# A change to a kernel

A Trainium2 kernel in raw Bass. Each change is traced through the code before it is run; then its result is given, and at the end why.

## The inputs

From the reference program:

~~~python
kernel_name = 'mk_gnn_preln_d2_gnn_r8_d794e8'
~~~

The reference program's inputs, by name, type and shape:

~~~text
x: float32 [6250, 128]
src: int32 [206250]
dst: int32 [206250]
edge_attr_64: float32 [206250, 64]
L0_gnn_Wl: float32 [128, 128]
L0_gnn_bl: float32 [128]
L0_gnn_Wr: float32 [128, 128]
L0_gnn_br: float32 [128]
L0_gnn_We: float32 [64, 128]
L0_gnn_att: float32 [4, 32]
L0_gnn_bias_out: float32 [128]
L0_gnn_gn_weight: float32 [128]
L0_gnn_gn_bias: float32 [128]
L0_gnn_gn_mean_scale: float32 [128]
L1_gnn_W: float32 [128, 128]
L1_gnn_att_src: float32 [8, 16]
L1_gnn_att_dst: float32 [8, 16]
L1_gnn_bias: float32 [128]
~~~

## The kernel

This version passes the check below. Parts that the changes do not touch are left out, as marked.

~~~python
from contextlib import ExitStack
import concourse.bass as bass
from concourse import mybir
F32 = mybir.dt.float32
I32 = mybir.dt.int32
BF16 = mybir.dt.bfloat16
U16 = mybir.dt.uint16
ALU = mybir.AluOpType
ACT = mybir.ActivationFunctionType
AX = mybir.AxisListType.X
DVE, PE, SPE, POOL = mybir.EngineType.DVE, mybir.EngineType.PE, mybir.EngineType.SP, mybir.EngineType.Pool
P = 128
NODES = 6250
EDGES = 206250
D = 128
DE = 64
WINDOWS = -(-NODES // P)
NP = WINDOWS * P
LASTW = NODES - (WINDOWS - 1) * P
GS = 3
# ... lines 21 to 23 left out
NG = 5
G = NG * GS
RING = 3
# ... lines 27 to 29 left out
KC = -(-(BATCHES + 2) * NG // P)
# ... lines 31 to 35 left out
SLOPE = 0.2
EPS = 1e-5
SLOTS = 16
CH = 7
CHUNKS = WINDOWS // CH
QUAD = 4
QUADS = -(-WINDOWS // QUAD)
AHEAD = 5
TRIO = [(0, 1, 2, 3), (4, 5, 6, 7), (8, 9, 10, 11, 12)]
ROOTS = {4: 0, 8: 1}
LAG = 6
# ... lines 47 to 52 stand in the diff
assert CHUNKS * CH == WINDOWS
class Names:
    pass
def bc(ap, *shape):
    return ap.to_broadcast(list(shape))
def settle(eng):
    eng.nop(nofuse=True)
class Kit:
    def __init__(self, nc, ctx):
        self.nc, self.ctx, self.used, self.live, self.spent = nc, ctx, {}, [], []
    def own(self, name):
        self.used[name] = self.used.get(name, 0) + 1
        return name if self.used[name] == 1 else f"{name}_{self.used[name]}"
    def sb(self, name, shape, dt=F32, ctx=None):
        return (ctx or self.ctx).enter_context(self.nc.sbuf_tensor(self.own(name), shape, dt))
    def ps(self, name, shape, dt=F32, ctx=None):
        return (ctx or self.ctx).enter_context(self.nc.psum_tensor(self.own(name), shape, dt))
    def sem(self, name, ctx=None, lasting=False):
        handle = self.nc.alloc_semaphore(name=self.own(name))
        if not lasting:
            self.live.append(handle)
        return handle
# ... lines 75 to 84 left out
def constants(nc, kit, t):
    made = kit.sem("c_made")
    sel = kit.sem("c_sel")
    with nc.Block() as block:
        @block.gpsimd
        def _(pool):
            pool.memset(t.ident[:, :], 0.0).then_inc(made, 1)
            pool.memset(t.ones[:, :], 1.0).then_inc(made, 1)
            pool.iota(t.iota_i[:, :], [[1, P]], base=0, channel_multiplier=0).then_inc(made, 1)
            pool.memset(t.valid[:, :], 0.0).then_inc(made, 1)
            pool.wait_ge(made, 4)
            pool.memset(t.valid[0:LASTW, :], 1.0).then_inc(sel, 1)
            pool.affine_select(out=t.ident[:, :], in_=t.ident[:, :], compare_op=ALU.not_equal, fill=1.0,
                               base=0, pattern=[[-1, P]], channel_multiplier=1).then_inc(sel, 1)
            pool.tensor_copy(t.iota[:, :], t.iota_i[:, :]).then_inc(sel, 1)
            pool.wait_ge(sel, 3)
def prepare(nc, kit, io, t, lay):
    H, C, R, RW = lay.H, lay.C, lay.R, lay.RW
    with ExitStack() as ctx:
        def sb(name, shape, dt=F32):
            return kit.sb(name, shape, dt, ctx)
# ... lines 106 to 126 left out
        sums = sb("sums", [P, 2, KC, GS])
# ... lines 128 to 138 left out
        stage = sb("stage", [P, WINDOWS, RW])
# ... lines 140 to 143 left out
        loaded, numbered, vec = kit.sem("t_loaded"), kit.sem("t_numbered"), kit.sem("t_vec")
# ... lines 145 to 154 left out
        made, staged, kept, stored = kit.sem("p_made"), kit.sem("p_staged"), kit.sem("p_kept"), kit.sem("p_stored", lasting=True)
# ... lines 156 to 160 left out
        block = ctx.enter_context(nc.Block())
# ... lines 162 to 170 left out
        def _(pool):
            pool.iota(group_no[:, :], [[1, GROUPS]], base=0, channel_multiplier=0).then_inc(numbered, 1)
            pool.iota(step_no_i[:, :], [[P, KC]], base=0, channel_multiplier=1).then_inc(numbered, 1)
            for c in range(KC):
                pool.wait_ge(vec, COUNTED[c] + 1)
                pool.indirect_dma_start(dstr[:, c, :], None, io.dst_rows,
                                        bass.IndirectOffsetOnAxis(group_i[:, c:c + 1], 0)).then_inc(rows_dst[c], 16)
            for a, b in STORES:
                pool.wait_ge(staged, b)
                pool.dma_start(lay.table[a * P:b * P, :].rearrange("(w p) d -> p w d", p=P), stage[:, a:b, :]).then_inc(stored, 16)
            pool.wait_ge(stored, 16 * len(STORES))
        @block.sync
        def _(sp):
# ... lines 184 to 225 left out
        def _(dve):
            n, m = [0], [0]
            def step(ins, wait=True):
                n[0] += 1
                ins.then_inc(vec, 1)
                if wait:
                    dve.wait_ge(vec, n[0])
# ... lines 233 to 258 left out
            def make_weights():
                dve.wait_ge(weights_in, 16 * 6)
                att_h = att[:, :].rearrange("p (h c) -> p h c", h=H)
                for to, rows, heads in ((both, P, 2), (t.we, DE + 1, 1), (bl, 1, 1)):
                    pr = prod[0:rows, 0:heads * H, :]
                    col = to[0:rows, :, C:C + 1]
                    wide = bc(att_h[0:rows].unsqueeze(1), rows, heads, H, C)
# ... lines 266 to 330 left out
        def _(act):
            def square(q):
                act.wait_ge(centred, q + 1)
                wide = (quad(q).stop - quad(q).start) * P
                act.activation(hT[:, columns(q)], xc[q % 2][:, 0:wide], ACT.Relu)
                if q >= 2:
                    act.wait_ge(var_made, quad(q - 2).stop)
                act.activation(sq[q % 2][:, 0:wide], xc[q % 2][:, 0:wide], ACT.Square).then_inc(squared, 1)
            def root(g):
                act.wait_ge(var_kept, g + 1)
                act.activation(std[:, windows_of(g)], var[:, windows_of(g)], ACT.Sqrt).then_inc(rooted, 1)
            def keep_rows(q):
                act.wait_ge(inverted, group_of(q) + 1)
                for w in quad(q):
                    act.wait_ge(staged, w + 1)
                    act.activation(lay.dst_table[:, w * RW:(w + 1) * RW], out[w % 3][:, RW:2 * RW], ACT.Copy,
                                   scale=std[:, w:w + 1]).then_inc(kept, 1)
            def keep_turned(i):
                what, c = divmod(i, KC)
                act.wait_ge(turned_ready, i + 1)
                to = (t.rel_k, t.last_k)[what][:, c * GE:(c + 1) * GE].rearrange("p (k j) -> p j k", j=GS)
                act.activation(to, turned[i % 2][:, 0:GE].rearrange("p (j k) -> p j k", j=GS), ACT.Copy).then_inc(turned_used, 1)
            for i, (a, b) in enumerate(PARTS):
                act.dma_start(xT[:, a * P:b * P], io.xT[:, a * P:b * P]).then_inc(x_in[i], 16)
            for q in range(QUADS):
                square(q)
                if q >= AHEAD:
                    keep_rows(q - AHEAD)
                if q in ROOTS:
                    root(ROOTS[q])
            for i in range(KC):
                keep_turned(i)
            root(2)
            for q in range(QUADS - AHEAD, QUADS):
                keep_rows(q)
            for i in range(KC, 2 * KC):
                keep_turned(i)
        @block.tensor
        def _(pe):
            def centre(q):
# ... lines 371 to 375 left out
                wide = (quad(q).stop - quad(q).start) * P
                pe.matmul(xc[q % 2][:, 0:wide], cent[:, :], xT[:, columns(q)], start=True, stop=True).then_inc(centred, 1)
            def variance(q):
# ... lines 379 to 381 left out
                for w in quad(q):
                    at = (w - quad(q).start) * P
                    pe.matmul(var_ps[:, w:w + 1], sq[q % 2][:, at:at + P], t.ones[:, 0:1], start=True, stop=True).then_inc(var_made, 1)
            def rows(q):
                for w in quad(q):
                    if w >= 3:
                        pe.wait_ge(staged, w - 2)
                        pe.wait_ge(kept, w - 2)
                    pe.matmul(out[w % 3][:, 0:2 * RW], hT[:, w * P:(w + 1) * P], both[:, :, :].rearrange("p h r -> p (h r)"),
                              start=True, stop=True).then_inc(made, 1)
            def turn(i):
                what, c = divmod(i, KC)
                pe.wait_ge(vec, KEYED[c] if what == 0 else FLAGGED)
# ... lines 395 to 420 left out
        self.no, self.slot, self.turn = no, slot, turn
# ... lines 422 to 427 left out
    def after(self, n=1):
# ... lines 429 to 440 left out
    for _ in range(n):
# ... lines 442 to 445 left out
def later(b, q, n, do, *more):
    at = b.after((q + n) // NG) if q + n >= NG else b
    if at.holds((q + n) % NG):
        do(at, (q + n) % NG, *more)
def edges(nc, kit, io, t, lay):
    H, C, R, RW, DW, VW = lay.H, lay.C, lay.R, lay.RW, lay.DW, lay.VW
    HG = H * G
    edge = lay.edge
    assert BATCHES % RING and NG % 2 == 1 and NG > RING and HG <= P and GS * RW <= 512 and 3 * G * HEADS <= 512
    with ExitStack() as ctx:
        def sb(name, shape, dt=F32):
            return kit.sb(f"{lay.n}_{name}", shape, dt, ctx)
        def ps(name):
            return kit.ps(f"{lay.n}_{name}", [P, 512], F32, ctx)
        def sem(name):
            return kit.sem(f"{lay.n}_{name}", ctx)
# ... lines 462 to 465 left out
        res = [sb(f"res{i}", [P, P + 1]) for i in range(RING)]
# ... lines 467 to 476 left out
        raw = sb("raw", [P, G, H])
# ... lines 478 to 481 left out
        before = sb("before", [1, 2, H, G])
# ... lines 483 to 485 left out
        fac_in, fac = sb("fac_in", [P, H]), sb("fac", [P, H])
        dif = sb("dif", [P, G, H])
        msg = [ps(f"msg{i}") for i in range(RING)]
        hotT_ps = ps("hotT_ps")
        agg = [ps("agg0"), ps("agg1")]
        mx = ps("mx")
        prob = ps("prob")
        ENDS, INITS, GAPS = P, 3 * P, 3 * P + 8
        gathered = [kit.sem(f"{lay.n}_gathered{i}", lasting=True) for i in range(4)]
        landed = sem("landed")
        resets_in = [sem(f"resets_in{i}") for i in range(RING)]
        prepared, staged = sem("prepared"), sem("staged")
        off_made, hot_made, hot_turned, hotT_made = sem("off_made"), sem("hot_made"), sem("hot_turned"), sem("hotT_made")
        msg_made, msg_added = sem("msg_made"), sem("msg_added")
        scored = sem("scored")
        if edge:
            attrs_in = [sem(f"attrs_in{i}") for i in range(NG)]
# ... lines 503 to 509 stand in the diff
        inits_taken, rescanned, top_made, top_turned = sem("inits_taken"), sem("rescanned"), sem("top_made"), sem("top_turned")
        dif_made, tops_kept, prob_made, prob_kept = sem("dif_made"), sem("tops_kept"), sem("prob_made"), sem("prob_kept")
        fac_made, rescaled = sem("fac_made"), sem("rescaled")
        val_made, agg_made, added = sem("val_made"), sem("agg_made"), sem("added")
        PREPARED = 4 + (RING + NG if edge else 0)
        ATTR = RW + H
        block = ctx.enter_context(nc.Block())
        def run(eng, batch, extra=0):
            for u in range(RING):
                batch(Batch(u, u, 0))
            with eng.Fori(1, TURNS) as r:
                for u in range(RING):
                    batch(Batch(r * RING + u, u, r))
            for no in range(TURNS * RING, BATCHES + extra):
# ... lines 524 to 528 left out
        def _(pool):
            pool.memset(chain_r[:, :, :, :], -1e3 * BIG).then_inc(prepared, 1)
            pool.memset(chain_m[:, :, :, :], -BIG).then_inc(prepared, 1)
            pool.memset(chain[:, :, :, :], -BIG).then_inc(prepared, 1)
            if edge:
                for u in range(RING):
                    pool.memset(val[u][:, :, ATTR + DE:ATTR + DE + 1], 1.0).then_inc(prepared, 1)
            def gather(group, slot, free):
                if free is not None:
                    pool.wait_ge(val_made, free)
                settle(pool)
                for j in range(GS):
                    at = (slot * GS + j) * RW
                    pool.indirect_dma_start(rows[:, at:at + RW], None, lay.table,
                                            bass.IndirectOffsetOnAxis(t.src_k[:, group * GS + j:group * GS + j + 1], 0)).then_inc(gathered[slot % 4], 16)
            def land(slot, turn):
                pool.wait_ge(gathered[slot % 4], (turn * (SLOTS // 4) + slot // 4 + 1) * GS * 16)
                pool.nop(nofuse=True).then_inc(landed, 1)
            for group in range(GROUPS):
                slot = group % SLOTS
                free = None
                if group >= SLOTS:
                    free = nc.values_load_multi_w_load_instructions(
                        t.ends[0:1, group - SLOTS:group - SLOTS + 1], engines=(POOL,), min_val=1, max_val=KP,
                        skip_runtime_bounds_check_because="one more than a step's number", bass_reorder=False)[1][0]
                gather(group, slot, free)
                if group:
                    land((group - 1) % SLOTS, (group - 1) // SLOTS)
            land((GROUPS - 1) % SLOTS, (GROUPS - 1) // SLOTS)
        @block.sync
        def _(sp):
            def load(b):
                if b.reuses:
                    sp.wait_ge(top_made, b.no - RING + 1)
                sp.dma_start(res[b.slot][0:HG, :],
                             bc(io.resets_r[bass.ds(b.no * G, G), :].unsqueeze(0), H, G, P + 1)).then_inc(resets_in[b.slot], 16)
                if edge:
                    groups = nc.values_load_multi_w_load_instructions(
                        t.groups[0:1, bass.ds(b.no * NG, NG)], engines=(SPE,), min_val=0, max_val=GROUPS,
                        skip_runtime_bounds_check_because="counts of groups")[1]
                    for q in filter(b.holds, range(NG)):
                        if b.some_before:
                            sp.wait_ge(msg_made, (b.no - 1) * NG + q + 1)
                            settle(sp)
                        sp.dma_start(attrT[q][0:DE, :], io.attrT[:, bass.ds(groups[q] * GE, GE)]).then_inc(attrs_in[q], 16)
                        if b.reuses:
                            sp.wait_ge(agg_made, (b.no - RING) * NG + q + 1)
                            settle(sp)
                        sp.dma_start(val[b.slot][:, q * GS:(q + 1) * GS, ATTR:ATTR + DE],
# ... lines 578 to 588 stand in the diff
                if b.reuses:
                    act.wait_ge(hot_made, (b.no - RING + 1) * NG)
                act.activation(place[b.slot][:, :], t.rel_k[:, bass.ds(b.no * G, G)], ACT.Copy, scale=-1.0).then_inc(staged, 1)
            def chain_resets(c):
                if c.some_before:
                    act.wait_ge(chained, 2 * c.no)
                act.activation(chain_r[0:1, 0, :, 1:G + 1], bc(t.rsum_f[0:1, bass.ds(c.no * G, G)].unsqueeze(1), 1, H, G), ACT.Copy)
                act.activation(chain_r[0:1, 1, :, G:0:-1], bc(t.rsum_b[0:1, bass.ds(c.no * G, G)].unsqueeze(1), 1, H, G),
                               ACT.Copy).then_inc(resets_kept, 1)
            def off_nodes(b, q):
                if q == 0:
                    act.wait_ge(staged, b.no + 1)
                if b.reuses:
                    act.wait_ge(agg_made, (b.no - RING) * NG + q + 1)
# ... lines 603 to 606 left out
            def one_hot(b, q):
                act.wait_ge(off_made, b.no * NG + q + 1)
                part = hot[b.slot][:, q * GS:(q + 1) * GS, :]
                act.activation(part, part, ACT.Relu, scale=-1.0, bias=t.ones[:, 0:1]).then_inc(hot_made, 1)
            def keep_turned(b, q):
                g = b.no * NG + q
                act.wait_ge(hot_turned, g + 1)
                if b.some_before or q >= RING:
                    act.wait_ge(msg_made, g + 1 - RING)
                if q == 0:
                    if b.reuses:
                        act.wait_ge(fac_made, b.no - RING + 1)
# ... lines 619 to 627 left out
            def factor(c):
# ... lines 629 to 631 left out
                act.activation(fac[:, :], fac_in[:, :], ACT.Exp, scale=hot0[c.slot][:, 0:1]).then_inc(fac_made, 1)
# ... lines 633 to 655 left out
        def _(pe):
# ... lines 657 to 664 left out
            def messages(b, q):
# ... lines 666 to 668 left out
                if edge:
                    pe.wait_ge(attrs_in[q], (b.no + 1) * 16)
                    if b.some_before or q >= RING:
                        pe.wait_ge(scored, g + 1 - RING)
                elif q == 0 and b.reuses:
                    pe.wait_ge(msg_added, b.no - RING + 1)
# ... lines 675 to 689 left out
            def turn_scores(c):
                pe.wait_ge(scored, c.ends_at() if edge else c.no + 1)
# ... lines 692 to 709 left out
            def sums(c, q):
# ... lines 711 to 752 left out
        def _(dve):
            dve.memset(t.acc[:, :], 0.0).then_inc(prepared, 1)
            if edge:
# ... lines 756 to 760 left out
                dve.tensor_copy(wide_att[:, :, :].rearrange("p (g h) c -> p g h c", h=H),
                                bc(t.att08[:, :, 0:C].unsqueeze(1), P, GS, H, C)).then_inc(spread_att, 1)
                dve.wait_ge(spread_att, 1)
            dve.wait_ge(prepared, PREPARED)
            if not edge:
                table = lay.dst_table[:, :].rearrange("p (w h) -> p w h", h=H)
                for k in range(3):
                    dve.tensor_copy(parts[:, :, k, :], (table, rest[:, 0], rest[:, 1])[k]).then_inc(split, 1)
                    if k < 2:
# ... lines 770 to 775 stand in the diff
            def needed(step):
                held[step] = nc.values_load_multi_w_load_instructions(
                    t.need[0:1, bass.ds(step, 1)], engines=(DVE,), min_val=1, max_val=GROUPS,
                    skip_runtime_bounds_check_because="clamped when made", bass_reorder=False)[1][0]
                return held[step]
            def add_rows(b, q):
# ... lines 782 to 785 left out
                part = msg[step_slot(b, q)][:, 0:GS * RW]
                dve.tensor_tensor(part, part, rows_of(need), ALU.add).then_inc(msg_added, 1)
            def messages_of(b, q):
                return msg[step_slot(b, q)][:, 0:GS * RW].rearrange("p (a r) -> p a r", r=R)
            def weigh(b, q):
                dve.wait_ge(msg_added, b.no * NG + q + 1)
                part = messages_of(b, q)[:, :, 0:C]
                dve.scalar_tensor_tensor(part, part, 0.0, wide_att[:, :, :], ALU.max, ALU.mult).then_inc(weighted, 1)
            def reduce(b, q):
                dve.wait_ge(weighted, b.no * NG + q + 1)
                if b.reuses and q == 0:
                    dve.wait_ge(dif_made, b.no - RING + 1)
                dve.tensor_reduce(score[b.slot][:, :, q * GS:(q + 1) * GS].rearrange("p h g -> p g h"),
                                  messages_of(b, q).rearrange("p (g h) r -> p g h r", h=H), AX, ALU.add).then_inc(scored, 1)
            def scores_gat(b):
# ... lines 801 to 805 left out
                for q in filter(b.holds, range(NG)):
# ... lines 807 to 810 left out
                    part = raw[:, q * GS:(q + 1) * GS, :]
                    dve.tensor_tensor(part, part, rows_of(need).rearrange("p (g h r) -> p g h r", h=H, r=R)[:, :, :, C],
                                      ALU.add).then_inc(joined, 1)
                if b.reuses:
                    dve.wait_ge(dif_made, b.no - RING + 1)
                dve.wait_ge(joined, b.ends_at())
                dve.scalar_tensor_tensor(score[b.slot][:, :, :].rearrange("p h g -> p g h"), raw[:, :, :], SLOPE, raw[:, :, :], ALU.mult, ALU.max).then_inc(scored, 1)
# ... lines 818 to 847 left out
            def chain_results(c):
# ... lines 849 to 853 left out
                dve.tensor_scalar(gap[0:1, 1, :], gap[0:1, 0, :], 0.0, same[:, 0:1], ALU.min, ALU.mult).then_inc(chained, 1)
# ... lines 855 to 868 left out
            def subtract_tops(c):
# ... lines 870 to 874 left out
                dve.tensor_tensor(val[c.slot][:, :, RW:RW + H], tops, bc(t.last_k[:, bass.ds(c.no * G, G)].unsqueeze(2), P, G, H),
                                  ALU.mult).then_inc(tops_kept, 1)
            def acc_of(win, width):
                return t.acc[:, bass.ds(win * VW, width)]
            def rescale(c):
# ... lines 880 to 884 left out
                dve.tensor_tensor(a, a, bc(fac[:, :].unsqueeze(2), P, H, R), ALU.mult).then_inc(rescaled, 1)
            def weigh_rows(c, q):
# ... lines 887 to 890 left out
                part = slice(q * GS, (q + 1) * GS)
                p = prob[:, q * GS * H:(q + 1) * GS * H]
                dve.tensor_tensor(val[c.slot][:, part, 0:RW].rearrange("p g (h r) -> p g h r", r=R)[:, :, :, 0:C],
                                  rows_of(need).rearrange("p (g h r) -> p g h r", h=H, r=R)[:, :, :, 0:C],
                                  bc(p.rearrange("p (g h) -> p g h", h=H).unsqueeze(3), P, GS, H, C), ALU.mult).then_inc(val_made, 1)
# ... lines 896 to 935 left out
            def batch(b):
                c, cc = behind(b, 1), behind(b, 2)
                for q in range(NG):
                    if edge:
                        later(b, q, 1, add_rows)
                    before_weigh(c, cc, q)
                    if edge and b.holds(q):
                        weigh(b, q)
                    before_reduce(c, q)
                    if edge and b.holds(q):
                        reduce(b, q)
                    if not edge and b.exists() and q == 4:
                        scores_gat(b)
                    after_reduce(c, cc, q)
            if edge:
# ... lines 951 to 956 stand in the diff
    C1, BW = lay.C, RW1 + DW1
    ATTR = RW + H
    with ExitStack() as ctx:
        def sb(name, shape):
            return kit.sb("m_" + name, shape, F32, ctx)
        def sem(name):
            return kit.sem("m_" + name)
        own = sb("own", [P, WINDOWS, RW])
        rc = sb("rc", [P, WINDOWS, 1])
        mean = [sb(f"mean{i}", [P, CH, DE]) for i in range(2)]
        meanT = [sb(f"meanT{i}", [DE + 1, CH * P]) for i in range(2)]
        mes_all = sb("mes", [P, 2 * CH * RW])
        mes = [mes_all[:, i * CH * RW:(i + 1) * CH * RW].rearrange("p (w r) -> p w r", r=RW) for i in range(2)]
        nodes = [mes_all[:, i * CH * D:(i + 1) * CH * D].rearrange("p (w d) -> p w d", d=D) for i in range(2)]
        sl, seen, old, new, den = (sb(k, [P, WINDOWS, H]) for k in ("sl", "seen", "old", "new", "den"))
        down, fac = sb("down", [P, 2, WINDOWS, H]), sb("fac", [P, 2, WINDOWS, H])
        wide_att = sb("wide_att", [P, CH * H, C])
# ... lines 974 to 976 left out
        part = sb("part", [P, 2])
        col = sb("col", [P, 8])
        junk = own[:, :, :].rearrange("p w r -> p (w r)")
        hn = [sb(f"hn{i}", [P, QUAD, D]) for i in range(2)]
        nm = sb("nm", [P, WINDOWS])
        stats = sb("stats", [P, WINDOWS, 6])
        var, dev = sb("var", [P, WINDOWS]), sb("dev", [P, WINDOWS])
# ... lines 984 to 989 stand in the diff
        acc = t.acc[:, :].rearrange("p (w v) -> p w v", v=VW)
        xr = low.dst_table[:, :].rearrange("p (w r) -> p w r", r=RW)
        x = low.dst_table[:, 0:WINDOWS * D].rearrange("p (w d) -> p w d", d=D)
        stage = t.acc[:, 0:WINDOWS * RW1].rearrange("p (w r) -> p w r", r=RW1)
        sums = acc[:, :, 0:RW].rearrange("p w (h r) -> p w h r", r=R)
        rows = own[:, :, :].rearrange("p w (h r) -> p w h r", r=R)
        table = cat[:, 0:RW1].rearrange("p (h r) -> p h r", r=R1)
        a_dst = lay.dst_table[:, :].rearrange("p (w h) -> p w h", h=H1)
        own_in = [sem(f"own_in{r}") for r in range(CHUNKS)]
# ... lines 999 to 1002 left out
        based, added, clipped, scored = sem("based"), sem("added"), sem("clipped"), sem("scored")
        vec, grown = sem("vec"), sem("grown")
        scaled, looped, joined = sem("scaled"), sem("looped"), sem("joined")
        gT_turned, gT_kept = sem("gT_turned"), sem("gT_kept")
        colsum, squared, rooted, affine = sem("colsum"), sem("squared"), sem("rooted"), sem("affine")
# ... lines 1008 to 1013 stand in the diff
        def chunk(r):
            return slice(r * CH, (r + 1) * CH)
        def quad(q):
            return slice(q * QUAD, min((q + 1) * QUAD, WINDOWS))
        def columns(q):
            return slice(quad(q).start * P, quad(q).stop * P)
        def trio(i):
            return slice(3 * i, min(3 * i + 3, WINDOWS))
        TRIOS = -(-WINDOWS // 3)
        def trios_of(q):
            return [i for i in range(TRIOS) if quad(q).start <= trio(i).stop - 1 < quad(q).stop]
# ... lines 1025 to 1028 left out
        @block.sync
        def _(sp):
            for r in range(CHUNKS):
                sp.dma_start(own[:, chunk(r), :], low.table[r * CH * P:(r + 1) * CH * P, :].rearrange("(w p) d -> p w d", p=P)).then_inc(own_in[r], 16)
            with nc.allow_non_contiguous_dma(reason="weights and parameters by feature"):
                for i, a in enumerate((io.gn_weight, io.gn_bias, io.gn_mean_scale, io.bias_out0)):
                    sp.dma_start(par[:, i:i + 1], a.rearrange("a d -> d a")).then_inc(par_in, 16)
                sp.dma_start(table[:, :, 0:C1], io.w1.rearrange("k (h c) -> k h c", h=H1)).then_inc(weights_in, 16)
# ... lines 1037 to 1047 stand in the diff
        @block.gpsimd
        def _(pool):
            def means_of(r):
                if r >= 2:
                    pool.wait_ge(turned_ready, 2 * (r - 1))
                pool.tensor_tensor(mean[r % 2][:, :, :], acc[:, chunk(r), ATTR:ATTR + DE], bc(rc[:, chunk(r), :], P, CH, DE), ALU.mult).then_inc(means, 1)
            def base(r):
                pool.wait_ge(own_in[r], 16)
                if r >= 2:
                    pool.wait_ge(scored, r - 1)
                pool.tensor_tensor(mes[r % 2][:, :, :], own[:, chunk(r), :], xr[:, chunk(r), :], ALU.add).then_inc(based, 1)
            kit.retire(pool, t.over)
            pool.wait_ge(counted, 2)
            means_of(0)
            means_of(1)
            for r in range(CHUNKS):
# ... lines 1064 to 1069 stand in the diff
                pe.wait_ge(means, r + 1)
                for w in range(CH):
                    half, at = divmod(w, 4)
                    if r and at == 0:
                        pe.wait_ge(meanT_ready, 2 * (r - 1) + half + 1)
                    ins = pe.transpose(turned[half][0:DE, at * P:(at + 1) * P], mean[r % 2][:, w, :], t.ident[:, :])
                    if w in (3, CH - 1):
                        ins.then_inc(turned_ready, 1)
            def products(r):
                pe.wait_ge(meanT_ready, 2 * (r + 1))
                for w in range(CH):
# ... lines 1081 to 1086 left out
            def turn_nodes(q):
                if q < 2:
                    pe.wait_ge(meanT_ready, 2 * CHUNKS)
                else:
                    pe.wait_ge(gT_kept, q - 1)
                pe.wait_ge(joined, (quad(q).stop - 1) // CH + 1)
# ... lines 1093 to 1109 left out
            def project(q):
                pe.wait_ge(hT_kept, q + 1)
                for w in range(quad(q).start, quad(q).stop):
                    i = w // 3
                    if i >= 2 and w % 3 == 0:
                        pe.wait_ge(staged, i - 1)
                    ins = pe.matmul(out[i % 2][:, (w % 3) * BW:(w % 3 + 1) * BW], gT[:, w * P:(w + 1) * P], cat[:, :], start=True, stop=True)
                    if w == trio(i).stop - 1:
                        ins.then_inc(made, 1)
# ... lines 1119 to 1124 left out
            pe.wait_ge(added, 3 * CHUNKS)
# ... lines 1126 to 1139 left out
        def _(act):
            def keep_means(r):
                if r >= 2:
                    act.wait_ge(ee_ready, 3 * (r - 1))
                for half in range(2):
                    act.wait_ge(turned_ready, 2 * r + half + 1)
                    at, n = half * 4, 4 - half
                    act.activation(meanT[r % 2][0:DE, at * P:(at + n) * P], turned[half][0:DE, 0:n * P], ACT.Copy).then_inc(meanT_ready, 1)
# ... lines 1148 to 1154 left out
            def apply(q):
                act.activation(gT[:, columns(q)], gT[:, columns(q)], ACT.Relu, bias=col[:, 4:5], scale=col[:, 3:4]).then_inc(y_made, 1)
# ... lines 1157 to 1170 left out
            def store_input(a, b):
                act.wait_ge(x_made, -(-b // QUAD))
                act.dma_start(io.x1[a * P:b * P, :].rearrange("(w p) d -> p w d", p=P), x[:, a:b, :]).then_inc(x_stored, 16)
            for r in range(CHUNKS):
                keep_means(r)
            act.wait_ge(vec, DOWN)
            act.activation(fac[:, :, :, :], down[:, :, :, :], ACT.Exp).then_inc(grown, 1)
# ... lines 1178 to 1182 left out
            for i in range(2):
                act.activation(junk[:, i * half:(i + 1) * half], gT[:, i * half:(i + 1) * half], ACT.Square, bias=col[:, 1:2], accum_out=part[:, i:i + 1]).then_inc(squared, 1)
# ... lines 1185 to 1203 left out
        def _(dve):
            n = [0]
            m = [0]
            def step(ins, wait=True):
                n[0] += 1
                ins.then_inc(vec, 1)
                if wait:
                    dve.wait_ge(vec, n[0])
# ... lines 1212 to 1221 left out
            def make_weights():
                dve.wait_ge(weights_in, 64)
                flat = raw[:, :].rearrange("p (h c) -> p h c", h=H1)
# ... lines 1225 to 1237 left out
            def score(r):
# ... lines 1239 to 1241 left out
                dve.scalar_tensor_tensor(pos, pos, 0.0, wide_att[:, :, :], ALU.max, ALU.mult).then_inc(clipped, 1)
                dve.wait_ge(clipped, r + 1)
                dve.tensor_reduce(sl[:, chunk(r), :], both, AX, ALU.add).then_inc(scored, 1)
            def factors():
                dve.wait_ge(scored, CHUNKS)
# ... lines 1247 to 1257 left out
            def scale(r):
                a = sums[:, chunk(r), :, 0:C]
                dve.tensor_tensor(a, a, bc(fac[:, 0, chunk(r), :].unsqueeze(3), P, CH, H, C), ALU.mult).then_inc(scaled, 1)
                b = rows[:, chunk(r), :, 0:C]
                dve.tensor_tensor(b, b, bc(fac[:, 1, chunk(r), :].unsqueeze(3), P, CH, H, C), ALU.mult).then_inc(looped, 1)
            def join(r):
                dve.wait_ge(scaled, r + 1)
                dve.wait_ge(looped, r + 1)
                if r >= 2:
                    dve.wait_ge(gT_turned, ((r - 1) * CH - 1) // QUAD + 1)
                dve.tensor_tensor(nodes[r % 2].rearrange("p w (h c) -> p w h c", c=C), rows[:, chunk(r), :, 0:C],
                                  sums[:, chunk(r), :, 0:C], ALU.add).then_inc(joined, 1)
# ... lines 1270 to 1287 left out
            def add_input(q):
                for i, (a, b) in enumerate(PARTS):
                    if a == quad(q).start:
                        dve.wait_ge(x_in[i], 16)
                dve.wait_ge(backed, q + 1)
                width = (quad(q).stop - quad(q).start) * D
                a = x[:, quad(q), :].rearrange("p w d -> p (w d)")
                dve.tensor_tensor(a, back[q % 2][:, 0:width], a, ALU.add).then_inc(x_made, 1)
                dve.wait_ge(x_made, q + 1)
                for w in range(quad(q).start, quad(q).stop):
                    dve.bn_stats(stats[:, w, :], x[:, w, :]).then_inc(counted_nodes, 1)
                dve.wait_ge(counted_nodes, quad(q).stop)
                dve.scalar_tensor_tensor(nm[:, quad(q)], stats[:, quad(q), 1], -1.0, stats[:, quad(q), 4], ALU.mult, ALU.subtract).then_inc(centred, 1)
            def spreads(g):
# ... lines 1302 to 1306 left out
                dve.tensor_tensor(dev[:, w], dev[:, w], dev[:, w], ALU.mult).then_inc(spread, 1)
                dve.wait_ge(spread, 4 * g + 3)
                dve.scalar_tensor_tensor(var[:, w], var[:, w], 4.0 / D, dev[:, w], ALU.mult, ALU.add).then_inc(spread, 1)
# ... lines 1310 to 1314 left out
            def stage_rows(i):
                w = trio(i)
                k = w.stop - w.start
                dve.wait_ge(made, i + 1)
                got = out[i % 2][:, 0:k * BW].rearrange("p (w b) -> p w b", b=BW)
                wide = std[:, w].unsqueeze(2)
                dve.tensor_tensor(a_dst[:, w, :], got[:, :, RW1:BW], bc(wide, P, k, DW1), ALU.mult)
                dve.tensor_tensor(stage[:, w, :], got[:, :, 0:RW1], bc(wide, P, k, RW1), ALU.mult).then_inc(staged, 1)
# ... lines 1323 to 1349 left out
def finish(nc, kit, io, t, lay):
    H, C, R, RW, VW = lay.H, lay.C, lay.R, lay.RW, lay.VW
    with ExitStack() as ctx:
        def sb(name, shape):
# ... lines 1354 to 1386 stand in the diff
            def step(ins, wait=True):
                n[0] += 1
                ins.then_inc(vec, 1)
# ... lines 1390 to 1399 stand in the diff
                step(dve.tensor_tensor(down[:, 0], old[:, :, :], new[:, :, :], ALU.subtract), False)
                step(dve.tensor_tensor(down[:, 1], sl[:, :, :], new[:, :, :], ALU.subtract), False)
# ... lines 1402 to 1441 stand in the diff
    lay.RW = H * lay.R
    lay.DW = lay.RW if edge else H
    lay.VW = lay.RW + H + (DE + 1 if edge else 0)
    lay.table, lay.x_in, lay.edge = table, x_in, edge
    lay.lin = SLOPE if edge else 1.0
    return lay
def program(nc, io):
    with ExitStack() as ctx:
        kit, t = Kit(nc, ctx), Names()
        io.tab_n = kit.dram("tab_n", (1, KP), U16)
        io.tab_i, io.tab_f = kit.dram("tab_i", (2, KP), I32), kit.dram("tab_f", (2, KT))
        io.key_lasts, io.key_firsts = kit.dram("key_lasts", (1 + KP,)), kit.dram("key_firsts", (KP + 1,))
        io.resets_r = kit.dram("resets_r", (KT, P + 1))
        io.x1 = kit.dram("x1", (NP, D))
        l0 = layer(kit, "gatv2", 4, kit.dram("table0", (NP, 4 * 33)), io.x, True, ctx)
        l1 = layer(kit, "gat", 8, kit.dram("table1", (NP, 8 * 17)), io.x1, False, ctx)
# ... lines 1458 to 1467 left out
        l1.dst_table = kit.sb("a_dst", [P, WINDOWS * l1.DW])
        with ExitStack() as low:
            l0.dst_table = kit.sb("xr", [P, WINDOWS * l0.DW], F32, low)
# ... lines 1471 to 1476 left out
            edges(nc, kit, io, t, l0)
            kit.reuse()
            t.over = kit.live[mine:]
            middle(nc, kit, io, t, l0, l1)
# ... lines 1481 to 1487 stand in the diff
    import numpy as np
    import concourse.bacc as bacc
    from concourse.bass_utils import run_bass_kernel_spmd as run
    def arr(name):
        return np.asarray(inputs[name])
    x = np.zeros((NP, D), np.float32)
    x[:NODES] = arr("x")
    src, dst = np.zeros(GP * GE, np.int32), np.full(GP * GE, NOWHERE, np.int32)
# ... lines 1496 to 1513 left out
    io = Names()
    io.x = given("x")
    io.xT = given("xT")
    io.src_cols = given("src_cols")
    io.dst_rows = given("dst_rows")
    io.dst_lasts = given("dst_lasts")
    io.attr = given("attr")
    io.attrT = given("attrT")
    io.wl = given("wl")
    io.bl = given("bl")
    io.wr = given("wr")
    io.br = given("br")
    io.we = given("we")
    io.att = given("att")
    io.bias_out0 = given("bias_out0")
    io.gn_weight = given("gn_weight")
    io.gn_bias = given("gn_bias")
    io.gn_mean_scale = given("gn_mean_scale")
    io.w1 = given("w1")
    io.att_src = given("att_src")
    io.att_dst = given("att_dst")
    io.bias1 = given("bias1")
    io.out = nc.dram_tensor("out", (NODES, D), F32, kind="ExternalOutput").ap()
# ... lines 1537 to 1539 left out
~~~

## The check

Each version is built for the chip and then run in the instruction-level simulator with its race detector on. The run must end, and the outputs must be finite and agree with the reference within bounds. A version can fail by a data race, a semaphore race, a deadlock, NaN or inf, wrong values, a read of memory that it has not written, or a refusal by the build. The simulator fills memory that was never written with NaN and refuses most reads of bytes that still belong to an earlier tile.

## Change 1, to the kernel above

~~~diff
--- before.py
+++ after.py
@@ -47,6 +47,7 @@
 SPREADS = {5: 0, 9: 1}
 ROOTED = {4: 0, 8: 1}
 WEIGHTS = 4
+HELPED = [1, 3]
 KEPT = {8: (0, 32)}
 PARTS = [(0, 4), (4, 16), (16, 28), (28, 40), (40, 49)]
 STORES = [(0, 16), (16, 32), (32, 44), (44, 49)]
@@ -503,7 +504,7 @@
             vals_in = [sem(f"vals_in{i}") for i in range(RING)]
             spread_att, weighted, padded = sem("spread_att"), sem("weighted"), sem("padded")
         else:
-            joined = sem("joined")
+            joined, looped = sem("joined"), sem("looped")
         turned, scanned, ends_made = sem("turned"), sem("scanned"), sem("ends_made")
         resets_kept = sem("resets_kept")
         chain_vec, chained, inits_made = sem("chain_vec"), sem("chained"), sem("inits_made")
@@ -578,11 +579,11 @@
                                      io.attr[bass.ds(groups[q] * GE, GE), :].rearrange("(j p) d -> p j d", p=P)).then_inc(vals_in[b.slot], 16)
             if edge:
                 kit.retire(sp, t.over)
+            if not edge:
+                sp.dma_start(t.own1[:, :, :], lay.table.rearrange("(w p) d -> p w d", p=P)).then_inc(t.own_in, 16)
             run(sp, load)
             if not edge:
-                sp.dma_start(t.own1[:, :, :], lay.table.rearrange("(w p) d -> p w d", p=P)).then_inc(t.last_in, 16)
                 sp.dma_start(t.x1[:, :].rearrange("p (w d) -> p w d", d=D), lay.x_in.rearrange("(w p) d -> p w d", p=P)).then_inc(t.last_in, 16)
-                sp.dma_start(t.bias1[:, :], bc(io.bias1, P, D)).then_inc(t.last_in, 16)
         @block.scalar
         def _(act):
             def stage(b):
@@ -770,6 +771,12 @@
                         dve.wait_ge(split, 2 * k + 1)
                         dve.tensor_tensor(rest[:, k], (table, rest[:, 0])[k], parts[:, :, k, :], ALU.subtract).then_inc(split, 1)
                         dve.wait_ge(split, 2 * k + 2)
+            def own_scores():
+                dve.wait_ge(t.own_in, 16)
+                a_dst = lay.dst_table[:, :].rearrange("p (w h) -> p w h", h=H)
+                dve.tensor_tensor(t.own_sc[:, :, :], t.own1[:, :, :].rearrange("p w (h r) -> p w h r", r=R)[:, :, :, C], a_dst, ALU.add).then_inc(looped, 1)
+                dve.wait_ge(looped, 1)
+                dve.scalar_tensor_tensor(t.own_sc[:, :, :], t.own_sc[:, :, :], SLOPE, t.own_sc[:, :, :], ALU.mult, ALU.max).then_inc(looped, 1)
             def rows_of(need):
                 return rows[:, bass.ds(((need - 1) & (SLOTS - 1)) * (GS * RW), GS * RW)]
             held = {}
@@ -951,6 +958,8 @@
                 add_rows(FIRST, 0)
             for no in range(BATCHES + 2):
                 batch(Batch(no, no % RING, no // RING))
+                if no == RING and not edge:
+                    own_scores()
 def middle(nc, kit, io, t, low, lay):
     H, C, R, RW, VW = low.H, low.C, low.R, low.RW, low.VW
     H1, R1, RW1, DW1 = lay.H, lay.R, lay.RW, lay.DW
@@ -984,6 +993,7 @@
         std = sb("std", [P, WINDOWS])
         cat = sb("w1", [P, BW])
         raw, att2 = sb("raw", [P, D]), sb("att2", [P, 2, D])
+        out_bias = sb("out_bias", [P, D])
         banks = [kit.ps(f"m_bank{i}", [P, 512], F32, ctx) for i in range(8)]
         turned, ee = banks[0:2], banks[2:5]
         gT_ps, back, hT_ps, out = banks[0:2], banks[2:4], banks[4:6], banks[6:8]
@@ -1008,6 +1018,7 @@
         y_made, backed, x_made, centred = sem("y_made"), sem("backed"), sem("x_made"), sem("centred")
         h_made, h_turned, hT_kept = sem("h_made"), sem("h_turned"), sem("hT_kept")
         stds, inverted, spread, counted_nodes = sem("stds"), sem("inverted"), sem("spread"), sem("counted_nodes")
+        biased, bias_in = sem("biased"), sem("bias_in")
         made, staged, stored, x_stored = sem("made"), sem("staged"), sem("stored"), sem("x_stored")
         OLD, DOWN, ALPHA = 2, 6, 11
         block = ctx.enter_context(nc.Block())
@@ -1037,11 +1048,12 @@
                 sp.dma_start(raw[:, :], io.w1).then_inc(weights_in, 16)
                 sp.dma_start(att2[:, 0, :], bc(io.att_src, P, D)).then_inc(weights_in, 16)
                 sp.dma_start(att2[:, 1, :], bc(io.att_dst, P, D)).then_inc(weights_in, 16)
+                sp.dma_start(out_bias[:, :], bc(io.bias1, P, D)).then_inc(bias_in, 16)
             sp.wait_ge(based, CHUNKS)
             for i, (a, b) in enumerate(PARTS):
                 sp.dma_start(x[:, a:b, :], io.x[a * P:b * P, :].rearrange("(w p) d -> p w d", p=P)).then_inc(x_in[i], 16)
             for a, b in STORES:
-                sp.wait_ge(staged, -(-b // 3) if b < WINDOWS else TRIOS)
+                sp.wait_ge(biased, -(-b // 3) if b < WINDOWS else TRIOS)
                 sp.dma_start(lay.table[a * P:b * P, :].rearrange("(w p) d -> p w d", p=P), stage[:, a:b, :]).then_inc(stored, 16)
             sp.wait_ge(stored, 16 * len(STORES))
             sp.wait_ge(x_stored, 16 * 2)
@@ -1064,6 +1076,12 @@
                 base(r)
                 if r + 2 < CHUNKS:
                     means_of(r + 2)
+            pool.wait_ge(bias_in, 16)
+            for i in range(TRIOS):
+                pool.wait_ge(staged, i + 1)
+                rows1 = stage[:, trio(i), :].rearrange("p w (h r) -> p w h r", r=R1)[:, :, :, 0:C1]
+                wide = bc(out_bias[:, :].rearrange("p (h c) -> p h c", h=H1).unsqueeze(1), P, trio(i).stop - trio(i).start, H1, C1)
+                pool.tensor_tensor(rows1, rows1, wide, ALU.add).then_inc(biased, 1)
         @block.tensor
         def _(pe):
             def turn_means(r):
@@ -1354,33 +1372,57 @@
             return kit.sb("f_" + name, shape, F32, ctx)
         def sem(name):
             return kit.sem("f_" + name)
-        raw, sl, seen, old, new, den = (sb(k, [P, WINDOWS, H]) for k in ("raw", "sl", "seen", "old", "new", "den"))
+        seen, old, new, den, loop_fac = (sb(k, [P, WINDOWS, H]) for k in ("seen", "old", "new", "den", "loop_fac"))
         down, fac = sb("down", [P, 2, WINDOWS, H]), sb("fac", [P, 2, WINDOWS, H])
-        res = [sb(f"res{i}", [P, CH, D]) for i in range(2)]
+        res = [sb(f"res{i}", [P, CH, D]) for i in range(3)]
+        sum_fac = kit.ps("f_sum_fac", [P, 512], F32, ctx)[:, 0:WINDOWS * H].rearrange("p (w h) -> p w h", h=H)
+        part = [kit.ps(f"f_part{i}", [P, 1024], F32, ctx)[:, 0:CH * D] for i in range(2)]
         acc = t.acc[:, :].rearrange("p (w v) -> p w v", v=VW)
         sums = acc[:, :, 0:RW].rearrange("p w (h r) -> p w h r", r=R)
         own = t.own1[:, :, :].rearrange("p w (h r) -> p w h r", r=R)
-        a_dst = lay.dst_table[:, :].rearrange("p (w h) -> p w h", h=H)
         vec, grown = sem("vec"), sem("grown")
-        scaled, looped, joined, biased = sem("scaled"), sem("looped"), sem("joined"), sem("biased")
-        made, stored = sem("made"), [sem("stored_even"), sem("stored_odd")]
-        SCORE, DOWN, ALPHA = 2, 7, 12
+        scaled, looped, joined, clipped = sem("scaled"), sem("looped"), sem("joined"), sem("clipped")
+        made, stored = [sem(f"made{i}") for i in range(3)], [sem(f"stored{i}") for i in range(3)]
+        DOWN, DENS, ALPHA = 5, 7, 9
         block = ctx.enter_context(nc.Block())
         def chunk(r):
             return slice(r * CH, (r + 1) * CH)
+        def flat(r):
+            return res[r % 3][:, :, :].rearrange("p w d -> p (w d)")
+        def input_of(r):
+            return t.x1[:, r * CH * D:(r + 1) * CH * D]
         @block.sync
         def _(sp):
             for r in range(CHUNKS):
-                sp.wait_ge(made, r + 1)
+                sp.wait_ge(made[r % 3], r // 3 + 1)
                 at, full = r * CH * P, CH if r < CHUNKS - 1 else CH - 1
-                sp.dma_start(io.out[at:at + full * P, :].rearrange("(w p) d -> p w d", p=P), res[r % 2][:, 0:full, :]).then_inc(stored[r % 2], 16)
-            sp.dma_start(io.out[NODES - LASTW:NODES, :], res[(CHUNKS - 1) % 2][0:LASTW, CH - 1, :]).then_inc(stored[(CHUNKS - 1) % 2], 16)
-            for e in range(2):
-                sp.wait_ge(stored[e], 16 * ((CHUNKS + 1 - e) // 2 + (1 if (CHUNKS - 1) % 2 == e else 0)))
+                sp.dma_start(io.out[at:at + full * P, :].rearrange("(w p) d -> p w d", p=P), res[r % 3][:, 0:full, :]).then_inc(stored[r % 3], 16)
+            sp.dma_start(io.out[NODES - LASTW:NODES, :], res[(CHUNKS - 1) % 3][0:LASTW, CH - 1, :]).then_inc(stored[(CHUNKS - 1) % 3], 16)
+            for e in range(3):
+                sp.wait_ge(stored[e], 16 * ((CHUNKS + 2 - e) // 3 + (1 if (CHUNKS - 1) % 3 == e else 0)))
         @block.scalar
         def _(act):
             act.wait_ge(vec, DOWN)
             act.activation(fac[:, :, :, :], down[:, :, :, :], ACT.Exp).then_inc(grown, 1)
+            for r in HELPED:
+                act.wait_ge(joined, r + 1)
+                if r >= 3:
+                    act.wait_ge(stored[r % 3], 16 * (r // 3))
+                act.activation(flat(r), part[r % 2], ACT.Relu).then_inc(clipped, 1)
+        @block.gpsimd
+        def _(pool):
+            def loop_rows(r):
+                b = own[:, chunk(r), :, 0:C]
+                pool.tensor_tensor(b, b, bc(loop_fac[:, chunk(r), :].unsqueeze(3), P, CH, H, C), ALU.mult).then_inc(looped, 1)
+            def add_clipped(i, r):
+                pool.wait_ge(clipped, i + 1)
+                pool.tensor_tensor(flat(r), flat(r), input_of(r), ALU.add).then_inc(made[r % 3], 1)
+            pool.wait_ge(vec, ALPHA)
+            pool.wait_ge(t.last_in, 16)
+            for r in range(CHUNKS):
+                loop_rows(r)
+                if r - 2 in HELPED:
+                    add_clipped(HELPED.index(r - 2), r - 2)
         @block.vector
         def _(dve):
             n = [0]
@@ -1390,10 +1432,7 @@
                 if wait:
                     dve.wait_ge(vec, n[0])
             def factors():
-                dve.wait_ge(t.last_in, 16 * 3)
-                step(dve.tensor_tensor(raw[:, :, :], own[:, :, :, C], a_dst, ALU.add))
-                step(dve.scalar_tensor_tensor(sl[:, :, :], raw[:, :, :], SLOPE, raw[:, :, :], ALU.mult, ALU.max), False)
-                assert n[0] == SCORE
+                sl = t.own_sc
                 step(dve.tensor_scalar(seen[:, :, :], sums[:, :, :, C], 0.5, BIG, ALU.is_gt, ALU.mult))
                 step(dve.scalar_tensor_tensor(old[:, :, :], seen[:, :, :], -BIG, acc[:, :, RW:RW + H], ALU.add, ALU.add))
                 step(dve.tensor_tensor(new[:, :, :], old[:, :, :], sl[:, :, :], ALU.max))
@@ -1402,40 +1441,39 @@
                 assert n[0] == DOWN
                 dve.wait_ge(grown, 1)
                 step(dve.tensor_tensor(den[:, :, :], sums[:, :, :, C], fac[:, 0], ALU.mult))
-                step(dve.tensor_tensor(den[:, :, :], den[:, :, :], fac[:, 1], ALU.add))
-                step(dve.tensor_scalar(den[:, :, :], den[:, :, :], 1e-16, None, ALU.add))
+                step(dve.scalar_tensor_tensor(den[:, :, :], den[:, :, :], 1e-16, fac[:, 1], ALU.add, ALU.add))
+                assert n[0] == DENS
                 step(dve.reciprocal(den[:, :, :], den[:, :, :]))
-                step(dve.tensor_tensor(fac[:, :, :, :], fac[:, :, :, :], bc(den[:, :, :].unsqueeze(1), P, 2, WINDOWS, H), ALU.mult))
+                step(dve.tensor_tensor(loop_fac[:, :, :], fac[:, 1], den[:, :, :], ALU.mult), False)
                 assert n[0] == ALPHA
-            def wide(i, r):
-                return bc(fac[:, i, chunk(r), :].unsqueeze(3), P, CH, H, C)
+                step(dve.tensor_tensor(sum_fac, fac[:, 0], den[:, :, :], ALU.mult))
+            def heads(flat_part):
+                return flat_part.rearrange("p (w h c) -> p w h c", h=H, c=C)
             def scale(r):
-                a, b = sums[:, chunk(r), :, 0:C], own[:, chunk(r), :, 0:C]
-                dve.tensor_tensor(a, a, wide(0, r), ALU.mult).then_inc(scaled, 1)
-                dve.tensor_tensor(b, b, wide(1, r), ALU.mult).then_inc(looped, 1)
+                if r - 2 in HELPED:
+                    dve.wait_ge(clipped, HELPED.index(r - 2) + 1)
+                elif r >= 2:
+                    dve.wait_ge(made[(r - 2) % 3], (r - 2) // 3 + 1)
+                dve.tensor_tensor(heads(part[r % 2]), sums[:, chunk(r), :, 0:C], bc(sum_fac[:, chunk(r), :].unsqueeze(3), P, CH, H, C),
+                                  ALU.mult).then_inc(scaled, 1)
             def join(r):
-                out = res[r % 2]
-                if r >= 2:
-                    dve.wait_ge(stored[r % 2], 16 * (r // 2))
                 dve.wait_ge(scaled, r + 1)
                 dve.wait_ge(looped, r + 1)
-                dve.tensor_tensor(out[:, :, :].rearrange("p w (h c) -> p w h c", c=C), sums[:, chunk(r), :, 0:C],
-                                  own[:, chunk(r), :, 0:C], ALU.add).then_inc(joined, 1)
-            def add_bias(r):
+                dve.tensor_tensor(heads(part[r % 2]), heads(part[r % 2]), own[:, chunk(r), :, 0:C], ALU.add).then_inc(joined, 1)
+            def add_input(r):
                 dve.wait_ge(joined, r + 1)
-                dve.tensor_tensor(res[r % 2][:, :, :], res[r % 2][:, :, :], bc(t.bias1[:, :].unsqueeze(1), P, CH, D), ALU.add).then_inc(biased, 1)
-            def add_input(r):
-                dve.wait_ge(biased, r + 1)
-                flat = res[r % 2][:, :, :].rearrange("p w d -> p (w d)")
-                dve.scalar_tensor_tensor(flat, flat, 0.0, t.x1[:, r * CH * D:(r + 1) * CH * D], ALU.max, ALU.add).then_inc(made, 1)
+                if r >= 3:
+                    dve.wait_ge(stored[r % 3], 16 * (r // 3))
+                dve.scalar_tensor_tensor(flat(r), part[r % 2], 0.0, input_of(r), ALU.max, ALU.add).then_inc(made[r % 3], 1)
             factors()
+            dve.wait_ge(t.last_in, 16)
             scale(0)
             for r in range(CHUNKS):
                 join(r)
                 if r + 1 < CHUNKS:
                     scale(r + 1)
-                add_bias(r)
-                add_input(r)
+                if r not in HELPED:
+                    add_input(r)
 def layer(kit, n, H, table, x_in, edge, ctx):
     lay = Names()
     lay.n, lay.H, lay.C, lay.R = n, H, D // H, D // H + 1
@@ -1481,7 +1519,8 @@
         kit.reuse()
         t.acc = kit.sb("acc1", [P, WINDOWS * l1.VW])
         t.own1, t.x1 = kit.sb("own1", [P, WINDOWS, l1.RW]), kit.sb("x1_rows", [P, WINDOWS * D])
-        t.bias1, t.last_in = kit.sb("bias1", [P, D]), kit.sem("last_in")
+        t.own_sc = kit.sb("own_scores", [P, WINDOWS, l1.H])
+        t.own_in, t.last_in = kit.sem("own_in"), kit.sem("last_in")
         edges(nc, kit, io, t, l1)
         finish(nc, kit, io, t, l1)
 def kernel(**inputs):
~~~

### Trace

**Step 1. The hunks in order.**
- `HELPED = [1, 3]`: new constant.
- edges, not edge: new semaphore `looped`.
- edges, SP: the `own1` load moves before `run` and signals `t.own_in`; the `x1` load stays on `t.last_in`; the `bias1` load is gone.
- edges, DVE: new `own_scores`, writing `t.own_sc`, called once after batch `no == RING`.
- middle: buffer `out_bias`, semaphores `biased`, `bias_in`, one new SP load, SP stores wait on `biased`, and a new Pool loop over 17 trios.
- finish: scores leave, `loop_fac`, `sum_fac` (PSUM) and two PSUM `part` tiles come in, `res` becomes three deep, `made` and `stored` become three each, and ACT and Pool help.
- program: `own_sc`, `own_in` replace `bias1`.

**Step 2. The own load and `own_scores`.** Is `own1` complete before it is read? SP issues the load as its first work in the l1 block, and DVE does `dve.wait_ge(t.own_in, 16)`. One DMA uses that semaphore, so 16 means all landed. The source `lay.table` was written in middle, where SP holds `sp.wait_ge(stored, 16 * len(STORES))` before the block ends. `a_dst` is `l1.dst_table`, written by `stage_rows` in middle. The first op writes `own_sc` [128, 49, 8], `wait_ge(looped, 1)` stands before the in-place second op, so the same-engine read-after-write is covered. The second increment has no waiter inside the block; its reader is in finish, a later block on the same engine, with many further DVE instructions and waits between. `own_scores` waits only for a DMA issued without a prerequisite, so no cycle arises.

**Step 3. Moving the bias.** Does adding the bias before aggregation give the same values? Columns 0:C1 of each head get `out_bias[h*16+c]`; column C1, the source score, is untouched. The result is sum of alpha times (h + b), and alpha over edges plus own loop sums to 1 up to 1e-16. Own rows come from the same table, so they carry b too. A node without edges has loop weight 1. Then Relu and the input are applied as before. Values agree up to rounding.

**Step 4. Middle ordering.** Pool waits `bias_in` 16, a single DMA on SP issued before `sp.wait_ge(based, ...)`. For i = 0 it waits `staged` 1, set by the stage write of trio 0; i = 16 waits 17 and covers window 48 only, k = 1. Operands are all SBUF fp32, shapes [128, k, 8, 16], legal for GpSimd. SP stores: b = 16 waits 6 (trio 5 covers windows 15 to 17), b = 32 waits 11, b = 44 waits 15, b = 49 waits 17. `biased` counts Pool instructions, each complete only when all eight cores are done. DVE's `stage_rows` as printed waits `made`, and PE waits `staged`, so neither waits on Pool's new loop in return. No cycle.

**Step 5. finish, `factors`.** Counts: seen 1, old 2, new 3, the two downs 4 and 5 = DOWN; den 6, den with 1e-16 and fac[:,1] 7 = DENS; reciprocal 8; loop_fac 9 = ALPHA; sum_fac 10, with a wait for 10. The loop_fac step has no wait of its own, but sum_fac does not read it. Pool waits `vec` 9; the Trainium skill's PSUM page puts the VectorE queue in strict FIFO, so the ninth increment is loop_fac's. Is `sum_fac` legal? Both inputs are SBUF, output 392 fp32 in one bank.

**Step 6. PSUM operands.** The Trainium skill's PSUM page says a second PSUM tensor input would read as zeros. `scale` reads sums (SBUF) and sum_fac (PSUM): one. `join` reads part (PSUM) and own (SBUF): one. `add_input` reads part and x1: one. All writes are 4-byte. Pool touches `own`, `loop_fac`, `res`, `x1`: all SBUF. `part` is 896 fp32, across two banks; the one-bank limit stated is for a matmul, and the advanced page allows one instruction to read several banks. Writes across banks get no ban for DVE, though the Trainium skill does not say it outright. Banks used: 1 + 2 + 2 = 5 of 8.

**Step 7. `part` reuse and collisions.** Order on DVE: scale 0; join 0, scale 1, add 0; join 1, scale 2; join 2, scale 3, add 2; join 3, scale 4; join 4, scale 5, add 4; join 5, scale 6, add 5; join 6, add 6.
- scale 2 waits made[0] ≥ 1, from add 0, earlier in order.
- scale 3 waits clipped 1: ACT has finished reading part[1].
- scale 4 waits made[2] ≥ 1, from add 2.
- scale 5 waits clipped 2.
- scale 6 waits made[1] ≥ 2: Pool for chunk 1, DVE for chunk 4.

While ACT reads part[1], DVE touches part[0] and sum_fac only, which are other banks. No collision.

**Step 8. `res`, `made`, `stored`.** Can a `made` wait be met by the wrong increment? made[0] gets DVE 0, Pool 3, DVE 6. Pool 3 follows clipped 2, and ACT for chunk 3 waits stored[0] ≥ 16, which SP issues only after made[0] ≥ 1. DVE 6 waits stored[0] ≥ 32, so after Pool 3. made[1] gets Pool 1, then DVE 4 behind stored[1] ≥ 16. made[2] gets DVE 2 and 5, the latter behind stored[2] ≥ 16. Every order is forced. Two stores share a semaphore in flight only for chunk 6 and the 106-row tail, and the final wait asks the whole total: stored[0] 64 (0, 3, 6, tail), stored[1] 32, stored[2] 32. These match.

**Step 9. Deadlock in finish.** Pool order: loop 0, 1, 2, 3, add 1, loop 4, 5, add 3, loop 6. Add 1 needs clipped 1, hence joined 2, hence looped 2: already done. Add 3 needs clipped 2, hence joined 4 and stored[0] 16; join 3 needs looped 4 and scale 3, which needs clipped 1. DVE add 4 needs stored[1] 16, hence Pool add 1, which stands before loop 4. Join 6 needs loop 6, after add 3. No cycle.

**Step 10. Pool reads of `own1` and `x1`.** Pool never waits `own_in`; DVE did so in the previous block, and Pool also waits `vec` 9, incremented by DVE after that. This chain closes it. `x1` has `wait_ge(t.last_in, 16)` on Pool and DVE; ACT does not read it, and ACT's output reaches Pool through `clipped`.

**Step 11. Space and removed waits.** The l1 edges section grows by 1568 - 512 = 1056 bytes, middle by 512; the full totals are not printed. Semaphores grow by a handful. `t.bias1` has no printed reader left, and `last_in` now expects 16, matching its one DMA.

**Step 12. Weighing.** No fault was found. The riskiest new access is the two-engine use of part[1], closed by `dve.wait_ge(clipped, HELPED.index(r - 2) + 1)`. The residue is space in l1 edges and rules about two-bank PSUM tiles. The forecast is a pass.

Verdict before the run: it passes the check (chance of passing: 83 in 100).

### Result

The version passed the check. It also gave the right result on a Trainium2 chip.

## Why change 1 passed

A near version failed with a data race:

~~~text
RaceCondition: Single-core race (core 0)
WRITE(f_part0) without proper synchronization with prior op READ(f_part0) which is DVE instruction #9770, but this WRITE is only synchronized with DVE instructions through #9769.
Prior Instruction I-76134 : DVE TensorScalarPtr wait:S[f_joined]>=1 out=[dt.float32@f_res0_set:[[896, 128], [1, 896]]] in=[dt.float32@f_part0_set:[[1024, 128], [1, 896]], 0, dt.float32@x1_rows_set:[[6272, 128], [1, 896]]] op0=AluOpType.max reverse0=False op1=AluOpType.add reverse1=False apply_transpose=False is_tensor_scalar_addr=False is_scalar_tensor_tensor=True is_tensor_tensor_scan=False negate_second_output=False  update:S[f_made0]++1
[cut]
~~~

From that version to this one:

~~~diff
--- before.py
+++ after.py
@@ -1453,4 +1453,6 @@
                 if r - 2 in HELPED:
                     dve.wait_ge(clipped, HELPED.index(r - 2) + 1)
+                elif r >= 2:
+                    dve.wait_ge(made[(r - 2) % 3], (r - 2) // 3 + 1)
                 dve.tensor_tensor(heads(part[r % 2]), sums[:, chunk(r), :, 0:C], bc(sum_fac[:, chunk(r), :].unsqueeze(3), P, CH, H, C),
                                   ALU.mult).then_inc(scaled, 1)
@@ -1468,7 +1470,7 @@
             scale(0)
             for r in range(CHUNKS):
+                join(r)
                 if r + 1 < CHUNKS:
                     scale(r + 1)
-                join(r)
                 if r not in HELPED:
                     add_input(r)
~~~

The place easiest to break is the reuse of `part`, only two deep: `scale(r)` overwrites the tile that chunk r - 2 is still being read from. For a chunk outside `HELPED`, that reader is `add_input` on DVE itself. What protects it is `dve.wait_ge(made[(r - 2) % 3], (r - 2) // 3 + 1)`: scale 2 waits made[0] ≥ 1, scale 4 waits made[2] ≥ 1, scale 6 waits made[1] ≥ 2.

The near version lacked that branch and issued `scale(r + 1)` before `join(r)`, so scale 2 directly followed add 0. The message agrees: the prior READ(f_part0) waits `S[f_joined]>=1` and updates `S[f_made0]`, which is add 0, and the write is synchronised only through #9769, one short of #9770. The writer is cut off, so scale 2 is likely.

The rule, that same-engine order alone does not order a write after a read here, comes from the message; the skill's warning measures same-engine read-after-write. Moving `join(r)` first adds no wait on add 0, since join 1 waits only on scale 1 and Pool's `looped`; that reorder alone was not run. Helped chunks are covered by the wait on `clipped`.

The chip run gave the right result; the race's effect on a chip was not run.

The trace in hindsight. The forecast was right. Step 7 decided it: "scale 2 waits made[0] ≥ 1, from add 0" is the very pair that the near version's message most likely shows. Step 12 ranked the two-engine use of part[1] as riskiest, while the near version broke on part[0], inside DVE; step 7 had closed that too. Recounted: vec 9 and 10, waits 6, 11, 15 and 17, stored totals 64, 32 and 32, growth 1056 and 512 bytes. 

The pass settles the doubts left in steps 6 and 11: the build took the 896-wide accesses to the two-bank PSUM tiles and found the space, and the chip gave the right result. Step 4 spoke only of printed waits, with part of `stage_rows`' neighbours left out, and step 11 had no space totals.

To carry over. When a change moves a double-buffered PSUM tile onto one engine that both reads and rewrites it, check that every rewrite is ordered after the last reader two chunks back by a wait, or by an explicit drain where reader and writer share the engine, for each kind of reader.
